# Layer norm, causal cosine attention and a top-two mixture-of-experts feed-forward

A Trainium2 kernel in raw Bass, and a series of changes to it. Each change is traced through the code, then its result is given.

The kernel is written as one instruction stream per engine inside a block, with counting semaphores as the only order between the streams. A first stage normalises the tokens and computes routing scores, and the vector queue turns these into slot numbers for each token and each of its two experts. `attention` then walks the batches through a first and a second half, with scores in PSUM, probabilities in `prob`, values in `v` and results added into `acc`. Between the halves the expert layer runs over tiles of `FT` slots: the pool queue, from the first half on, scatters token rows into `slot_x`, the sync queue loads tiles and stores results to `slot_y`, and gathers bring them back for `combine`. The sync queue stores finished batches of `acc` to `out` and waits for `16 * NB` on `stored` at the end.

## The inputs

The reference program's inputs, by name, type and shape:

~~~text
L0_attn_x: float32 [16, 512, 128]
L0_attn_Wq: float32 [128, 128]
L0_attn_Wk: float32 [128, 128]
L0_attn_Wv: float32 [128, 128]
L0_attn_Wo: float32 [128, 128]
L0_ffn_Wr: float32 [8, 128]
L0_ffn_W1: float32 [8, 512, 128]
L0_ffn_b1: float32 [8, 512]
L0_ffn_W2: float32 [8, 128, 512]
L0_ffn_b2: float32 [8, 128]
~~~

## The kernel

This version passes the check below. Parts that the changes do not touch are left out, as marked.

~~~python
from contextlib import ExitStack
import concourse.bass as bass
from concourse import mybir
P = 128
ALU = mybir.AluOpType
ACT = mybir.ActivationFunctionType
AX = mybir.AxisListType
F32 = mybir.dt.float32
F16 = mybir.dt.float16
I32 = mybir.dt.int32
def build(nc, x, Wq, Wk, Wv, Wo, Wr, W1, b1, W2_, b2, out):
    NB, N, D = x.shape
    E, M, _ = W1.shape
    H, DH = 16, D // 16
    TB = N // P
    T = NB * TB
    QH, NQ = 4, H // 4
    MC = M // P
    TOPK = 2
    FJ = 2
    FT = FJ * P
    FSH = FT.bit_length() - 1
    FFN_TILES = (TOPK * NB * N + E * (FT - 1)) // FT
    SLOTS = FFN_TILES * FT
    HALF = NB // 2
    EARLY = (TOPK * HALF * N - E * (FT - 1) + FT - 1) // FT
    COVER = (TOPK * HALF * N + E * (FT - 1)) // FT
    BACK0 = COVER + 7
    MOVES = TB * TOPK
    SCALE, NORM_EPS, LN_EPS = 8.0, 1e-12, 1e-5
    UP = 64.0
    NQK = 2 * H
    WV0, WEND = E + 2 * D, E + 3 * D
    B1C, W2C, B2C = M, M + MC, 2 * M + MC
    WX = B2C + D
    ST = 4 * TB
    SELECT = 11
    UN = 5
    UW = 1024
    PARTS = [(0, 0, P, P, N - P), (0, 0, 0, 0, P), (1, 1, P, P, N - P), (3, 1, 0, 3 * P, P), (2, 4, 0, 2 * P, 2 * P)]
    KEPT = [0, 2, 1, 3, 4]
    VW = 2 * DH + 2
    with ExitStack() as ctx:
        def sb(name, shape, dt=F32):
            return ctx.enter_context(nc.sbuf_tensor(name, shape, dt))
        def sem(name):
            return ctx.enter_context(nc.semaphore(name))
        def sems(names):
            return [sem(n) for n in names.split()]
        def pair(name):
            return [sem(f"{name}{s}") for s in range(2)]
        def dram(name, shape, dt=F32):
            return nc.dram_tensor(name, shape, dt).ap()
# ... lines 54 to 96 left out
        counts = sb("counts", [P, 2, E])
        upto = sb("upto", [P, 4, E])
        ends = sb("ends", [P, 3, E])
        begins = sb("begins", [P, 3, E])
        jumps = sb("jumps", [P, 2, E])
        tile_at = sb("tile_at", [P, 1])
        weight = sb("weight", [P, 3 * E])
# ... lines 104 to 112 left out
        rnb = sb("rnb", [P, TB, NQK])
        qn = sb("qn", [P, NQK, DH])
        dup = sb("dup", [P, TB, 2, H, 4 * DH], F16)
        qks = sb("qks", [P, 2, 2, NQ, N], F16)
        vn = sb("vn", [P, TB * H, DH])
        v = sb("v", [P, TB * H, VW])
        rs = sb("rs", [P, TB, QH, 2])
        turn = sb("turn", [P, 3 * N])
        osb = turn[:, 0:N]
        on = turn[:, N:2 * N].rearrange("p (t d) -> p t d", t=TB)
        ot = turn[:, 2 * N:3 * N]
        later = turn[:, 0:T * E * T * E // P // 2].bitcast(F16).rearrange("p (c t e) -> p c t e", t=T, e=E)
        idx = sb("idx", [P, 2, TB, TOPK], I32)
        rows = sb("rows", [P, 2, TOPK, TB, D])
        mine = rows[:, 0, 1].rearrange("p t (u e) -> p (t u) e", e=E)
        place = rows[:, 1, 1].rearrange("p t (u e) -> p (t u) e", e=E)
        flat_rows = rows[:].rearrange("p a c t d -> p (a c t d)")
        half_sums = flat_rows[:, 0:512].rearrange("p (t h d) -> p t h d", t=TB, h=NQK)
        quarter_sums = flat_rows[:, 512:768].rearrange("p (t h d) -> p t h d", t=TB, h=NQK)
        sums = flat_rows[:, 1024:1280].rearrange("p (s t h) -> p s t h", s=2, t=TB)
        flat_xs = xs[:].rearrange("p a s t d -> p (a s t d)")
        xg = flat_xs[:, 0:2 * FT].rearrange("p (s j d) -> p s j d", s=2, j=FJ)
        xgt = flat_xs[:, 2 * FT:4 * FT].rearrange("p (s n) -> p s n", s=2)
        ys = flat_xs[:, 4 * FT:6 * FT].rearrange("p (s j d) -> p s j d", s=2, j=FJ)
        hs = flat_prob[:, 0:2 * MC * FT].rearrange("p (s c n) -> p s c n", s=2, c=MC)
        ws = flat_prob[:, 2 * MC * FT:2 * MC * FT + 2 * WX].rearrange("p (s w) -> p s w", s=2)
        assert 2 * MC * FT + 2 * WX <= UN * UW and D == P and NB * TB * E == 512
        psum = ctx.enter_context(nc.psum_tensor("psum", [P, 8, 512], F32))
        score = [psum[:, 2 * s:2 * s + 2, :].rearrange("p a b -> p (a b)") for s in range(2)]
        ps_o, ps_pa, ps_pc = psum[:, 4, :], psum[:, 5, :], psum[:, 7, :]
        made, zero_made = sems("made zero_made")
# ... lines 144 to 154 left out
        pick_ready, picked, plan_ready = sems("pick_ready picked plan_ready")
        xt_in, proj_done, rn_done, qn_done, proj_evac = sems("xt_in proj_done rn_done qn_done proj_evac")
        hi_done, dup_done = sems("hi_done dup_done")
        qk_turned = [sem(f"qk_turned{t}") for t in range(TB)]
        scored, exp_done, masked, masked2 = sems("scored exp_done masked masked2")
        v_ready, pv_done, o_evac, otr_done = sems("v_ready pv_done o_evac otr_done")
        rs_done, norm_done, ontr_done, ot_ready = sems("rs_done norm_done ontr_done ot_ready")
        outp_done, added, idx_ready, combined, stored = sems("outp_done added idx_ready combined stored")
        rows_in, moved, xg_in, y_out = pair("rows_in"), pair("moved"), pair("xg_in"), pair("y_out")
        xgtr_done, xgt_ready, w1_ready, w2_ready, hid_done = sems("xgtr_done xgt_ready w1_ready w2_ready hid_done")
        gelu_done, y_done, ys_ready = sems("gelu_done y_done ys_ready")
        block = ctx.enter_context(nc.Block())
        def some(count):
            return not isinstance(count, int) or count > 0
        def counted_by(eng, count):
            return count if isinstance(count, int) else eng.to_reg(count)
        def known(i, value):
            return isinstance(i, int) and i == value
        def at(i, n=1):
            return slice(i, i + n) if isinstance(i, int) else bass.ds(i, n)
        def batch_rows(t, b):
            return t.rearrange("b (t p) d -> p (b t) d", p=P)[:, at(TB * b, TB), :]
        def batch_cols(b):
            return xn_cols.rearrange("b d n -> d b n")[:, at(b), :].rearrange("d b n -> d (b n)")
        def tile_rows(t, k):
            return t.rearrange("(u p) d -> p u d", p=P)[:, at(FJ * k, FJ), :]
# ... lines 181 to 188 left out
        def attention(eng, body, between):
            for b in range(3):
                body(b, b % 2)
            with eng.Fori(1, HALF // 2 - 1) as i:
                body(2 * i + 1, 1)
                body(2 * i + 2, 0)
            body(HALF - 1, 1)
            between()
            body(HALF, 0, second=True)
            with eng.Fori(HALF // 2, NB // 2 - 2) as i:
                body(2 * i + 1, 1, second=True)
                body(2 * i + 2, 0, second=True)
            body(NB - 3, 1, second=True)
            body(NB - 2, 0, second=True)
            body(NB - 1, 1, second=True, last=True)
# ... lines 204 to 212 left out
        def _(sp):
            def load_x(i, par):
                for s in range(2):
                    if some(2 * i + s - 3):
                        sp.wait_ge(xn_ready, 2 * i + s - 3)
                    sp.dma_start(xs[:, par, s], batch_rows(x, 2 * i + s)).then_inc(xs_in[par][s], 16)
# ... lines 219 to 232 left out
            def step(i, par, j):
                if not known(i, 0):
                    store(i - 1, 1 - par)
                load_weights(i)
                if not (known(i, NB // 2 - 2) or known(i, NB // 2 - 1)):
                    load_x(i + 2, par)
            load_x(0, 0)
            sp.dma_start(wall[:, 0:E], Wr.rearrange("e d -> d e"), allow_slow_non_contiguous=True).then_inc(w_in, 16)
            sp.dma_start(wall[:, E:E + D], Wq).then_inc(w_in, 16)
            sp.dma_start(wall[:, E + D:WV0], Wk).then_inc(w_in, 16)
# ... lines 243 to 246 left out
            def load_xt(b):
                if some(TB * b):
                    sp.wait_ge(proj_done, TB * b)
                sp.dma_start(xt[:], batch_cols(b)).then_inc(xt_in, 16)
# ... lines 251 to 264 left out
            def load_rows(m, j):
                if some(8 * MOVES * (m - j)):
                    sp.wait_ge(moved[j], 8 * MOVES * (m - j))
                sp.dma_start(rows[:, j, 0], batch_rows(xn_rows, m)).then_inc(rows_in[j], 16)
            sp.wait_ge(norms_ready, NB)
            load_rows(0, 0)
# ... lines 271 to 289 left out
            def load_acc(first, tiles):
                acc_rows = x.rearrange("b (t p) d -> p (b t) d", p=P)
                sp.dma_start(acc[:, first:first + tiles, :], acc_rows[:, first:first + tiles, :]).then_inc(acc_in, 16)
            load_acc(0, T // 2)
            def store_out(m):
                sp.wait_ge(added, m + 1)
                sp.dma_start(batch_rows(out, m), acc[:, at(TB * m, TB), :]).then_inc(stored, 16)
            def body(b, par, second=False, last=False):
                if not last:
                    for t in range(TB):
                        turn_qk(b + 1, t, 1 - par)
                if not (last or known(b, HALF - 1)):
                    if not known(b, NB - 2):
                        load_xt(b + 2)
                if not second:
                    if not known(b, 0):
                        load_rows(b + 1, 1 - par)
                else:
                    if not known(b, HALF):
                        count = counted_by(sp, MOVES * (b - 1))
                        sp.wait_ge(made, 1)
                        sp.wait_ge(combined, count)
                        store_out(b - HALF - 1)
                        store_out(b - 2)
            def load_tile(k, s):
                if some(k - 1):
                    sp.wait_ge(xgtr_done, k - 1)
                sp.dma_start(xg[:, s], tile_rows(slot_x, k)).then_inc(xg_in[s], 16)
            def store_tile(k, s):
                sp.wait_ge(ys_ready, k + 1)
                sp.dma_start(tile_rows(slot_y, k), ys[:, s]).then_inc(y_out[s], 16)
            def between():
                for j in range(2):
                    sp.wait_ge(moved[j], 8 * MOVES * HALF)
                for k in range(3):
                    load_tile(k, k % 2)
                load_rows(HALF + 1, 1)
                def step(k, s):
                    if isinstance(k, int) and k + 3 == EARLY:
                        for j in range(2):
                            sp.wait_ge(moved[j], 8 * MOVES * NB)
                    if not isinstance(k, int) or k + 3 < FFN_TILES:
                        load_tile(k + 3, 1 - s)
                    if not known(k, 0):
                        store_tile(k - 1, 1 - s)
                    if known(k, 3):
                        load_xt(HALF + 1)
                    if isinstance(k, int) and k < 4:
                        load_acc(T // 2 + T // 8 * k, T // 8)
                    if isinstance(k, int) and k % 3 == 1 and HALF + 1 + k // 3 < NB and k > 3:
                        load_rows(HALF + 1 + k // 3, (HALF + 1 + k // 3) % 2)
                for k in range(2 * ((EARLY - 1) // 2)):
                    step(k, k % 2)
                with sp.Fori((EARLY - 1) // 2, FFN_TILES // 2 - 1) as i:
                    step(2 * i, 0)
                    step(2 * i + 1, 1)
                for k in range(2 * (FFN_TILES // 2 - 1), FFN_TILES):
                    step(k, k % 2)
                store_tile(FFN_TILES - 1, (FFN_TILES - 1) % 2)
            attention(sp, body, between)
            sp.wait_ge(combined, MOVES * NB)
            store_out(NB - 2)
            store_out(NB - 1)
            sp.wait_ge(stored, 16 * NB)
        @block.gpsimd
        def _(pool):
            pool.memset(zeros[:], 0.0).then_inc(zero_made, 1)
            pool.memset(identf[:], 1.0)
            pool.memset(identh[:], 1.0)
            pool.memset(before[:], 1.0)
            pool.memset(causal[:], 1.0)
            pool.memset(v[:], 0.0)
            pool.iota(consti[:, 0:E], pattern=[[-1, E]], base=E, channel_multiplier=0)
            pool.iota(consti[:, E:], pattern=[[1, 1]], base=0, channel_multiplier=FT)
            pool.memset(upto[:], 0.0)
            pool.memset(weight[:], 1.0)
            pool.memset(ones[:], 1.0).then_inc(made, 1)
# ... lines 367 to 370 left out
            pool.affine_select(out=before[:], in_=before[:], compare_op=ALU.is_gt, fill=0.0, base=0,
                               pattern=[[1, P]], channel_multiplier=-1)
            pool.affine_select(out=causal[:], in_=causal[:], compare_op=ALU.is_ge, fill=0.0, base=0,
                               pattern=[[1, P]], channel_multiplier=-1).then_inc(made, 1)
            pool.tensor_copy(back[:], consti[:, 0:E])
# ... lines 376 to 406 left out
            def step(i, par, j):
                if not known(i, 0):
                    sum_squares(i - 1)
            stage_a(pool, step)
            sum_squares(NB // 2 - 1)
            def move(m, j, o, back, early=False):
                if o == 0:
                    before_it = 8 * MOVES * ((NB + m if back else m) - j)
                    if some(before_it):
                        pool.wait_ge(moved[j], before_it)
                    pool.tensor_copy(idx[:, j], slots[:, at(TB * m, TB), :]).then_inc(idx_ready, 1)
                    count = counted_by(pool, (NB + m if back else m) + 1)
                    pool.wait_ge(made, 1)
                    pool.wait_ge(idx_ready, count)
                    if back:
                        count = counted_by(pool, MOVES * (m - 1))
                        pool.wait_ge(made, 1)
                        if some(count):
                            pool.wait_ge(combined, count)
                    else:
                        count = counted_by(pool, 8 * (m - j) + 16)
                        pool.wait_ge(made, 1)
                        pool.wait_ge(rows_in[j], count)
                t, c = o // TOPK, o % TOPK
                done = slot_y[0:COVER * FT, :] if early else slot_y
                where = bass.IndirectOffsetOnAxis(ap=idx[:, j, t, c:c + 1], axis=0)
                if back:
                    pool.indirect_dma_start(rows[:, j, c, t, :], None, done, where).then_inc(moved[j], 16)
                else:
                    pool.indirect_dma_start(slot_x, where, rows[:, j, 0, t, :], None).then_inc(moved[j], 16)
            def exps_done(count):
                count = counted_by(pool, count)
                pool.wait_ge(made, 1)
                pool.wait_ge(exp_done, count)
            def mask_inner(n, w, u):
                exps_done(UN * n + u + 1)
                p = prob[:, w % 2, KEPT[u], :].rearrange("p (r a c) -> p r a c", r=2, c=P)[:, :, 0:2]
                pool.affine_select(out=p, in_=p, compare_op=ALU.is_ge, fill=0.0, base=0,
                                   pattern=[[0, 2], [0, 2], [1, P]], channel_multiplier=-1).then_inc(masked, 1)
            def mask_first(n, w):
                exps_done(UN * n + 3)
                p = prob[:, w % 2, 0:2, :].rearrange("p u (r c) -> p (u r) c", r=2)[:, :, 0:P]
                pool.affine_select(out=p, in_=p, compare_op=ALU.is_ge, fill=0.0, base=0,
                                   pattern=[[0, QH], [1, P]], channel_multiplier=-1).then_inc(masked, 1)
            def body(b, par, second=False, last=False):
# ... lines 452 to 454 left out
                for w in range(NQ):
                    n = NQ * b + w
                    for half in range(2):
                        if half == 0:
                            mask_inner(n, w, 1)
                        else:
                            mask_first(n, w)
                            mask_inner(n, w, 3)
# ... lines 463 to 467 left out
                        if known(b, 0):
                            order = [], [], [], [0, 1], [2, 3], [4, 5], [6], [7]
                        if last:
                            order = [0, 1], [2, 3], [4, 5], [6, 7], [], [], [], []
                        for o in order[slot]:
                            move(b, par, o, second)
            def between():
                with pool.Fori(HALF // 2, NB // 2) as i:
                    for j in range(2):
                        for o in range(MOVES):
                            move(2 * i + j, j, o, False)
                for s in range(2):
                    pool.wait_ge(y_out[s], 16 * ((COVER + 1 - s) // 2))
                for j in range(2):
                    for o in range(MOVES):
                        move(j, j, o, True, early=True)
                with pool.Fori(1, HALF // 2) as i:
                    for j in range(2):
                        for o in range(MOVES):
                            move(2 * i + j, j, o, True, early=True)
            attention(pool, body, between)
        @block.scalar
        def _(act):
            def deviation(i):
                for s in range(2):
                    act.wait_ge(mv_ready, 2 * i + s + 1)
                    act.activation(std[:, s], mv[:, s, :, 1], ACT.Sqrt).then_inc(std_ready, 1)
            def squares(i, s):
                for t in range(TB):
                    tile = TB * (2 * i + s) + t
                    if t == 0 and some(2 * i + s - 1):
                        act.wait_ge(ss_ready, 2 * i + s - 1)
                    act.wait_ge(joint_done, tile + 1)
                    act.activation(sq[:, s, t, :], psum[:, 2 + t, E:WV0], ACT.Square)
                    act.copy(logits[:, at(tile), :], psum[:, 2 + t, 0:E].rearrange("p (a e) -> p a e", a=1))\
                        .then_inc(sq_ready, 1)
            def roots(i):
                for s in range(2):
                    act.wait_ge(ss_ready, 2 * i + s + 1)
                    act.activation(norms[:, at(TB * (2 * i + s), TB), :], sums[:, s], ACT.Sqrt, scale=1.0 / UP ** 2)\
                        .then_inc(norms_ready, 1)
# ... lines 509 to 533 left out
            def copy_o(k):
                act.wait_ge(pv_done, 2 * k + 2)
                if some(k):
                    act.wait_ge(otr_done, k)
                act.copy(osb, ps_o).then_inc(o_evac, 1)
# ... lines 539 to 559 left out
            def between():
                copy_o(2 * HALF - 1)
                act.wait_ge(selected, T // ST)
                act.activation(gapx[:, 0, :], gap[:], ACT.Exp).then_inc(gap_exp, 1)
                expert_tiles(act, gelus)
# ... lines 565 to 567 left out
        def _(pe):
            pe.wait_ge(made, 2)
            def joint(i, par):
                for s in range(2):
                    pe.wait_ge(xts_ready, 2 * i + s + 1)
                    for t in range(TB):
                        tile = TB * (2 * i + s) + t
                        if some(tile - TB + 1):
                            pe.wait_ge(sq_ready, tile - TB + 1)
                        pe.matmul(psum[:, 2 + t, 0:WV0], xts[:, par, s, t * P:(t + 1) * P], wall[:, 0:WV0],
                                  start=True, stop=True).then_inc(joint_done, 1)
            def step(i, par, j):
                for s in range(2):
# ... lines 581 to 599 left out
            stage_a(pe, step)
            def project(b, t):
                tile = TB * b + t
                if t == 0:
                    pe.wait_ge(xt_in, 16 * (b + 1))
                    if some(b - 2):
                        pe.wait_ge(added, b - 2)
                if not known(b, 0):
                    pe.wait_ge(proj_evac, tile - 1)
                bank = psum[:, t, :] if known(b, 0) else psum[:, 5 + t % 2, :]
                pe.matmul(bank[:, 0:3 * D], xt[:, t * P:(t + 1) * P], wall[:, E:WEND],
                          start=True, stop=True).then_inc(proj_done, 1)
            pairs = v[:].rearrange("p (m j) x -> p m (j x)", j=2)
            def scores(b, par, w, u):
                n = NQ * b + w
                if w == 0 and u == 0:
                    for t in range(TB):
                        pe.wait_ge(qk_turned[t], 16 * (b + 1))
                if some(UN * n + u - 1):
                    pe.wait_ge(exp_done, UN * n + u - 1)
                s = score[(w + u) % 2]
                q = 2 * (w // 2) + u // 2
                if u == 4:
                    parts = [(2 * (w // 2) + ch, 2, ch * 2 * P, 2 * P, 2 * P) for ch in range(2)]
                elif u % 2 == 0:
                    parts = [(q, 0, 0, 0, N)]
                else:
                    parts = [(q, 1, P, P, N - P), (q, 3, 0, 3 * P, P)]
                for q, kt, col, first, cols in parts:
                    for r in range(2):
                        g = 64 * r + 32 * (w % 2)
                        mm = pe.matmul(s[:, r * N + col:r * N + col + cols], qks[g:g + 32, par, 1, q, kt * P:(kt + 1) * P],
                                       qks[g:g + 32, par, 0, q, first:first + cols], start=True, stop=True)
                mm.then_inc(scored, 1)
            def weigh(b, w, parts):
                n, odd = NQ * b + w, w % 2
                for i in parts:
                    kt, slot, col, first, cols = PARTS[i]
                    if i == 0:
                        if not odd and some(2 * b + w // 2):
                            pe.wait_ge(o_evac, 2 * b + w // 2)
                        pe.wait_ge(exp_done, UN * n + 3)
                    if i == 1:
                        pe.wait_ge(masked, 3 * n + 2)
                    if i == 2:
                        pe.wait_ge(masked, 3 * n + 3)
                    if i == 4:
                        pe.wait_ge(masked2, n + 1)
                    for g in range(QH):
                        ch, r = g // 2, g % 2
                        u = slot if slot == 4 else slot + 2 * ch
                        c = r * N + col + (ch * cols if slot == 4 else 0)
                        pair = QH * (w // 2) + g
                        lhs = pairs[:, kt * H // 2 + pair, odd * (DH + 1):odd * (DH + 1) + VW]
                        mm = pe.matmul(ps_o[32 * g:32 * g + VW, first:first + cols], lhs,
                                       prob[:, w % 2, KEPT[u], c:c + cols], start=(i == 0 and not odd),
                                       stop=(i == 4 and odd == 1), skip_group_check=True)
                if parts[-1] == 4:
                    mm.then_inc(pv_done, 1)
            def turn_o(k):
                pe.wait_ge(o_evac, k + 1)
                for t in range(TB):
                    mm = pe.transpose(ps_pc[:, t * P:(t + 1) * P], osb[:, t * P:(t + 1) * P], identf[:])
                mm.then_inc(otr_done, 1)
            def turn_on(b):
                pe.wait_ge(norm_done, 2 * (b + 1))
                for t in range(TB):
                    mm = pe.transpose(ps_pc[:, t * P:(t + 1) * P], on[:, t, :], identf[:])
                mm.then_inc(ontr_done, 1)
            def out_project(b, projected):
                pe.wait_ge(ot_ready, b + 1)
                pe.wait_ge(proj_evac, projected)
                for t in range(TB):
                    mm = pe.matmul(ps_pa[:, t * D:(t + 1) * D], ot[:, t * P:(t + 1) * P], wo[:],
                                   start=True, stop=True)
                mm.then_inc(outp_done, 1)
# ... lines 676 to 699 left out
            mm.then_inc(counted, 1)
            pe.matmul(ps_pc, before[:], flat_both, start=True, stop=False)
            for c in range(T * E // P):
                mm = pe.matmul(ps_pc, totals[:, c, :], later[:, c].rearrange("p t e -> p (t e)"),
                               start=False, stop=(c == T * E // P - 1))
            mm.then_inc(placed, 1)
            pe.wait_ge(bt_ready, 1)
            pe.wait_ge(v_ready, 1)
            def body(b, par, second=False, last=False):
                if known(b, HALF):
                    pe.wait_ge(gelu_done, MC * FFN_TILES)
                    pe.wait_ge(ys_ready, FFN_TILES)
                for w in range(NQ):
                    weighs = not (w == 0 and (known(b, 0) or known(b, HALF)))
                    before_this = (b, w - 1) if w else (b - 1, NQ - 1)
                    scores(b, par, w, 0)
                    if w == 1 and not known(b, 0):
# ... lines 717 to 719 left out
                    elif w == 3:
                        if some(2 * b):
                            pe.wait_ge(norm_done, 2 * b)
                        if some(b):
                            pe.wait_ge(ot_ready, b)
                        else:
                            pe.wait_ge(plan_ready, 1)
                        turn_o(2 * b)
                    if known(b, 0) and w == 1:
                        pe.wait_ge(pick_ready, 1)
                        pe.matmul(ps_pc[:, 0:FFN_TILES], pick[:], identh[:, 0:FFN_TILES], start=True, stop=True)\
                            .then_inc(picked, 1)
                    scores(b, par, w, 1)
                    if weighs:
                        if w == 1:
                            pe.wait_ge(v_ready, b + 1)
                            if known(b, 0):
                                pe.wait_ge(routed, 1)
                        weigh(*before_this, [0])
                    scores(b, par, w, 2)
                    if weighs:
                        weigh(*before_this, [1, 2])
                    if not last:
                        if w == 0:
                            project(b + 1, 0)
                        elif w == 2:
                            project(b + 1, 3)
                    if w == 3 and not known(b, 0):
                        out_project(b - 1, TB * (b + 1) if last else TB * (b + 2))
                    scores(b, par, w, 3)
                    if weighs:
                        weigh(*before_this, [3, 4])
                    if w == 1 and not known(b, 0):
                        turn_on(b - 1)
                    scores(b, par, w, 4)
                    if not last:
                        if w == 0:
                            project(b + 1, 1)
                        elif w == 1:
                            project(b + 1, 2)
            def between():
                weigh(HALF - 1, NQ - 1, range(5))
                pe.wait_ge(o_evac, 2 * HALF)
                pe.wait_ge(proj_evac, TB * (HALF + 1))
                pe.wait_ge(norm_done, 2 * HALF - 1)
                pe.wait_ge(added, HALF - 1)
                def turn_x(k, s):
                    pe.wait_ge(xg_in[s], 8 * (k - s) + 16)
                    if some(k - 1):
                        pe.wait_ge(xgt_ready, k - 1)
                    for j in range(FJ):
                        mm = pe.transpose(psum[:, 4 + s, j * P:(j + 1) * P], xg[:, s, j, :], identf[:])
                    mm.then_inc(xgtr_done, 1)
                def hidden(k, s):
                    pe.wait_ge(xgt_ready, k + 1)
                    pe.wait_ge(w1_ready, k + 1)
                    if some(MC * (k - 1)):
                        pe.wait_ge(gelu_done, MC * (k - 1))
                    for c in range(MC):
                        mm = pe.matmul(psum[:, 2 * s + c // 2, (c % 2) * FT:(c % 2 + 1) * FT],
                                       ws[:, s, c * P:(c + 1) * P], xgt[:, s, :], start=True, stop=True)
                        if c % 2:
                            mm.then_inc(hid_done, 1)
                def outputs(k, s):
                    pe.wait_ge(w2_ready, k + 1)
                    pe.wait_ge(gelu_done, MC * (k + 1))
                    if some(k - 1):
                        pe.wait_ge(ys_ready, k - 1)
                    for j in range(FJ):
                        for c in range(MC):
                            mm = pe.matmul(psum[:, 6 + s, j * D:(j + 1) * D], hs[:, s, c, j * P:(j + 1) * P],
                                           ws[:, s, W2C + c * D:W2C + (c + 1) * D],
                                           start=(c == 0), stop=(c == MC - 1))
                    mm.then_inc(y_done, 1)
                turn_x(0, 0)
                def step(k, s):
                    if not isinstance(k, int) or k + 1 < FFN_TILES:
                        turn_x(k + 1, 1 - s)
                    hidden(k, s)
                    if not known(k, 0):
                        outputs(k - 1, 1 - s)
                expert_tiles(pe, step)
                outputs(FFN_TILES - 1, (FFN_TILES - 1) % 2)
# ... lines 803 to 810 left out
        def _(dve):
            back_t = back[:].rearrange("p (a e) -> p a e", a=1).broadcast_to([P, ST, E])
            def by_expert(ap):
                return ap.rearrange("p (t a) -> p t a", a=1).broadcast_to([P, ST, E])
            def select(h, c):
# ... lines 816 to 829 left out
                dve.wait_ge(sel, k + 2)
                dve.tensor_tensor(mark[:], mark[:], back_t, ALU.mult).then_inc(sel, 1)
                dve.wait_ge(sel, k + 3)
                dve.tensor_reduce(rank[:, c], mark[:], AX.X, ALU.max).then_inc(sel, 1)
# ... lines 834 to 836 left out
                if c == 0:
                    dve.scalar_tensor_tensor(out=spent[:], in0=hot[:, 0, tiles, :], scalar=-3.0e38, in1=src,
                                             op0=ALU.mult, op1=ALU.add).then_inc(sel, 1)
                else:
                    dve.tensor_tensor(both[:, tiles, :], hot[:, 0, tiles, :], hot[:, 1, tiles, :], ALU.add)
                    dve.tensor_tensor(gap[:, tiles], top[:, 1], top[:, 0], ALU.subtract).then_inc(selected, 1)
            def statistics(i, par, j):
# ... lines 844 to 859 left out
                for s in range(2):
                    dve.wait_ge(r_step, 2 * i + 2)
                    if some(2 * i + s - 1):
                        dve.wait_ge(std_ready, 2 * i + s - 1)
                    dve.tensor_scalar(mv[:, s, :, 1], mv[:, s, :, 1], LN_EPS, None, ALU.add).then_inc(mv_ready, 1)
            def normalise(i, par):
                for s in range(2):
# ... lines 867 to 897 left out
            def next_step():
                nonlocal steps
                steps += 1
                return steps
            def prepare(b, t):
                tile = TB * b + t
                if t == 0:
# ... lines 905 to 911 left out
                    if some(b):
                        dve.wait_ge(v_ready, b)
                dve.wait_ge(proj_done, tile + 1)
                if some(tile):
# ... lines 916 to 922 left out
                dve.tensor_copy(vn[:, t * H:(t + 1) * H, :], bank[:, 2 * D:3 * D].rearrange("p (h d) -> p h d", d=DH))\
                    .then_inc(proj_evac, 1)
                dve.wait_ge(qn_done, tile + 1)
                q_to = dup[:, t, 0].rearrange("p h (a b d) -> p h a b d", a=2, b=2)
                k_to = dup[:, t, 1].rearrange("p h (a b d) -> p h a b d", a=2, b=2)
                def twice(ap):
                    return ap.rearrange("p h (a d) -> p h a d", a=1).broadcast_to([P, H, 2, DH])
# ... lines 930 to 935 left out
            def copy_v(b):
                dve.wait_ge(proj_evac, TB * (b + 1))
                if some(NQ * b):
                    dve.wait_ge(pv_done, NQ * b)
                dve.tensor_copy(v[:, :, 0:DH], vn[:]).then_inc(v_ready, 1)
            select(T // ST - 2, 1)
            dve.wait_ge(norms_ready, 1)
# ... lines 943 to 954 left out
            dve.wait_ge(counted, 2)
            def stepped(ins):
                ins.then_inc(r_step, 1)
                dve.wait_ge(r_step, next_step())
# ... lines 959 to 966 left out
            while shift < E:
                stepped(dve.tensor_tensor(cnt[:, level + 1, :, E:], cnt[:, level, :, E:],
                                          cnt[:, level, :, E - shift:2 * E - shift], ALU.add))
                level, shift = level + 1, 2 * shift
            running = cnt[:, level, :, E:]
            whole, part = running[:, 0, E - 1:E], running[:, 1, E - 1:E]
            dve.tensor_copy(ends[:, 0], running[:, 0])
            dve.tensor_scalar(ends[:, 1], running[:, 1], whole, None, ALU.add)
            stepped(dve.tensor_scalar(ends[:, 2], running[:, 2], whole, part, ALU.add, ALU.add))
            dve.tensor_tensor(begins[:], ends[:], sizes, ALU.subtract)
            dve.tensor_scalar(lastf[:, 1], counts[:, 1], 0.0, None, ALU.is_gt)
            dve.tensor_scalar(mark[:, 0, :], sizes[:, 1], 0.0, None, ALU.is_gt)
            dve.tensor_scalar(mark[:, 1, :], sizes[:, 2], 0.0, None, ALU.is_gt)
            stepped(dve.tensor_tensor(lastf[:, 0], ends[:, 1], ends[:, 0], ALU.subtract))
            dve.tensor_tensor(begins[:], begins[:], upto[:, 0:3], ALU.subtract)
            stepped(dve.tensor_tensor(lastf[:, 0], lastf[:, 0], mark[:, 0, :], ALU.mult))
            dve.tensor_tensor(jumps[:], begins[:, 1:3], begins[:, 0:2], ALU.subtract)
            stepped(dve.tensor_tensor(lastf[:, 0], lastf[:, 0], ends[:, 0], ALU.add))
            stepped(dve.tensor_tensor(lastf[:, 2], ends[:, 2], lastf[:, 0], ALU.subtract))
            stepped(dve.tensor_tensor(lastf[:, 2], lastf[:, 2], mark[:, 1, :], ALU.mult))
            stepped(dve.tensor_tensor(lastf[:, 0], lastf[:, 0], lastf[:, 2], ALU.add))
            stepped(dve.tensor_scalar(lastf[:, 0], lastf[:, 0], 1.0 / FT, -1.0, ALU.mult, ALU.add))
            stepped(dve.tensor_tensor(lastf[:, 2], lastf[:, 0], back[:], ALU.add))
            stepped(dve.scalar_tensor_tensor(out=lastf[:, 3], in0=lastf[:, 2], scalar=-float(FFN_TILES + E),
                                             in1=lastf[:, 1], op0=ALU.add, op1=ALU.mult))
            dve.scalar_tensor_tensor(out=last_i[:], in0=lastf[:, 3], scalar=float(FFN_TILES + E), in1=back[:],
                                     op0=ALU.add, op1=ALU.subtract).then_inc(lasts_ready, 1)
            dve.wait_ge(placed, 1)
            dve.wait_ge(norms_ready, NB)
            for h in range(2):
                some_tiles = slice(h * T // 2, (h + 1) * T // 2)
                ranks = ps_pc.rearrange("p (t e) -> p t e", e=E)[:, some_tiles, :]
                def of_half(ap):
                    return ap[:, h:h + 1, :].broadcast_to([P, T // 2, E])
                dve.tensor_tensor(logits[:, some_tiles, :], ranks, of_half(upto[:, 1:3]), ALU.is_ge)
                stepped(dve.tensor_tensor(place[:, some_tiles, :], ranks, of_half(begins), ALU.add))
                stepped(dve.tensor_tensor(logits[:, some_tiles, :], logits[:, some_tiles, :], of_half(jumps), ALU.mult))
                stepped(dve.tensor_tensor(place[:, some_tiles, :], place[:, some_tiles, :], logits[:, some_tiles, :],
                                          ALU.add))
            for c in range(TOPK):
                dve.tensor_tensor(mine, hot[:, c], place, ALU.mult).then_inc(r_step, 1)
                dve.wait_ge(r_step, next_step())
                with nc.allow_low_precision(reason="one number that isn't zero, and whole"):
                    dve.tensor_reduce(slots[:, :, c], mine, AX.X, ALU.add).then_inc(r_step, 1)
                dve.wait_ge(r_step, next_step())
            dve.memset(ps_o, 0.0).then_inc(r_step, 1)
            dve.wait_ge(r_step, next_step())
            dve.sem_inc(routed, 1)
            stepped(dve.tensor_scalar(past[:], ends[:].rearrange("p c e -> p (c e)"), tile_at[:], None, ALU.is_le))
            stepped(dve.tensor_tensor(past[:], past[:], weight[:], ALU.mult))
            stepped(dve.tensor_reduce(expert[:], past[:], AX.X, ALU.add))
            dve.tensor_scalar(pick[:], ones[:], expert[:], None, ALU.mult).then_inc(pick_ready, 1)
            def write_plan():
                dve.wait_ge(picked, 1)
                dve.tensor_copy(tile_i[:], ps_pc[:, 0:FFN_TILES]).then_inc(plan_ready, 1)
            def mask2(n, q):
                dve.wait_ge(exp_done, UN * (n + 1))
                p = prob[:, q % 2, QH, :].rearrange("p (g c) -> p g c", g=QH)[:, :, 0:P]
                dve.tensor_tensor(p, p, causal[:].rearrange("p (a c) -> p a c", a=1).broadcast_to([P, QH, P]), ALU.mult)\
                    .then_inc(masked2, 1)
            def divide(k, half):
# ... lines 1028 to 1034 left out
                dve.tensor_tensor(to, o[:, :, :, 0:VW].rearrange("p t c (j y) -> p t c j y", j=2)[:, :, :, :, 0:DH],
                                  rs[:].rearrange("p t c (j a) -> p t c j a", a=1).broadcast_to([P, TB, QH, 2, DH]),
                                  ALU.mult).then_inc(norm_done, 1)
            def add_attention(b, combines):
                dve.wait_ge(outp_done, b + 1)
# ... lines 1040 to 1045 left out
            def combine(m, j, part):
                for o in part:
                    c, t = o // TB, o % TB
                    if o == part[0]:
                        count = counted_by(dve, 8 * MOVES * (NB + m - j) + 16 * MOVES)
                        dve.wait_ge(made, 1)
                        dve.wait_ge(moved[j], count)
                    if c:
                        count = counted_by(dve, MOVES * m + o - TB + 1)
# ... lines 1055 to 1058 left out
                    dve.scalar_tensor_tensor(out=a, in0=r, scalar=gate[:, c, at(TB * m + t)], in1=a,
                                             op0=ALU.mult, op1=ALU.add).then_inc(combined, 1)
            def body(b, par, second=False, last=False):
                for w in range(NQ):
# ... lines 1063 to 1096 left out
            def between():
                mask2(NQ * HALF - 1, NQ - 1)
                dve.wait_ge(gap_exp, 1)
                dve.tensor_scalar(gapx[:, 1], gapx[:, 0], 1.0, None, ALU.add).then_inc(r_step, 1)
                dve.wait_ge(r_step, next_step())
                dve.reciprocal(gate[:, 0], gapx[:, 1]).then_inc(r_step, 1)
                dve.wait_ge(r_step, next_step())
                dve.tensor_tensor(gate[:, 1], gate[:, 0], gapx[:, 0], ALU.mult).then_inc(r_step, 1)
                dve.wait_ge(r_step, next_step())
                dve.wait_ge(b2_in, 16)
# ... lines 1107 to 1116 left out
                def copy_w2(k, s, e):
                    if some(k - 1):
                        dve.wait_ge(y_done, k - 1)
                        dve.wait_ge(ys_ready, k - 1)
                    dve.tensor_copy(ws[:, s:s + 1, W2C:WX], wexp[:, at(e), W2C:WX]).then_inc(w2_ready, 1)
                def copy_x(k, s):
                    dve.wait_ge(xgtr_done, k + 1)
                    if some(2 * (k - 1)):
                        dve.wait_ge(hid_done, 2 * (k - 1))
                    dve.tensor_copy(xgt[:, s, :], psum[:, 4 + s, 0:FT]).then_inc(xgt_ready, 1)
                def copy_y(k, s):
                    dve.wait_ge(y_done, k + 1)
# ... lines 1129 to 1167 left out
_INS = ["L0_attn_x", "L0_attn_Wq", "L0_attn_Wk", "L0_attn_Wv", "L0_attn_Wo", "L0_ffn_Wr", "L0_ffn_W1", "L0_ffn_b1",
        "L0_ffn_W2", "L0_ffn_b2"]
def kernel(**inputs):
# ... lines 1171 to 1175 left out
    for name in _INS:
        a = _np.ascontiguousarray(inputs[name])
        arrays[f"in_{name}"] = a
        args.append(nc.dram_tensor(f"in_{name}", a.shape, mybir.dt.from_np(a.dtype), kind="ExternalInput").ap())
    shape = arrays["in_L0_attn_x"].shape
    args.append(nc.dram_tensor("out_0", shape, F32, kind="ExternalOutput").ap())
# ... lines 1182 to 1185 left out
~~~

## The check

Each version is built for the chip and then run in the instruction-level simulator with its race detector on. The run must end, and the outputs must be finite and agree with the reference within bounds. A version can fail by a data race (a PSUM bank conflict among them), a semaphore race, a deadlock, NaN or inf, wrong values, a read of memory that it has not written, or a refusal by the build. The simulator fills memory that was never written with NaN and refuses most reads of bytes that still belong to an earlier tile.

## Change 1, to the kernel above

~~~diff
--- before.py
+++ after.py
@@ -125,6 +125,7 @@
         idx = sb("idx", [P, 2, TB, TOPK], I32)
         rows = sb("rows", [P, 2, TOPK, TB, D])
         mine = rows[:, 0, 1].rearrange("p t (u e) -> p (t u) e", e=E)
+        over = rows[:, 0, 0].rearrange("p t (u e) -> p (t u) e", e=E)
         place = rows[:, 1, 1].rearrange("p t (u e) -> p (t u) e", e=E)
         flat_rows = rows[:].rearrange("p a c t d -> p (a c t d)")
         half_sums = flat_rows[:, 0:512].rearrange("p (t h d) -> p t h d", t=TB, h=NQK)
@@ -310,7 +311,8 @@
                         sp.wait_ge(made, 1)
                         sp.wait_ge(combined, count)
                         store_out(b - HALF - 1)
-                        store_out(b - 2)
+                        if not known(b, HALF + 1):
+                            store_out(b - 2)
             def load_tile(k, s):
                 if some(k - 1):
                     sp.wait_ge(xgtr_done, k - 1)
@@ -348,6 +350,7 @@
                 store_tile(FFN_TILES - 1, (FFN_TILES - 1) % 2)
             attention(sp, body, between)
             sp.wait_ge(combined, MOVES * NB)
+            store_out(HALF - 1)
             store_out(NB - 2)
             store_out(NB - 1)
             sp.wait_ge(stored, 16 * NB)
@@ -998,10 +1001,10 @@
                 ranks = ps_pc.rearrange("p (t e) -> p t e", e=E)[:, some_tiles, :]
                 def of_half(ap):
                     return ap[:, h:h + 1, :].broadcast_to([P, T // 2, E])
-                dve.tensor_tensor(logits[:, some_tiles, :], ranks, of_half(upto[:, 1:3]), ALU.is_ge)
+                dve.tensor_tensor(over[:, some_tiles, :], ranks, of_half(upto[:, 1:3]), ALU.is_ge)
                 stepped(dve.tensor_tensor(place[:, some_tiles, :], ranks, of_half(begins), ALU.add))
-                stepped(dve.tensor_tensor(logits[:, some_tiles, :], logits[:, some_tiles, :], of_half(jumps), ALU.mult))
-                stepped(dve.tensor_tensor(place[:, some_tiles, :], place[:, some_tiles, :], logits[:, some_tiles, :],
+                stepped(dve.tensor_tensor(over[:, some_tiles, :], over[:, some_tiles, :], of_half(jumps), ALU.mult))
+                stepped(dve.tensor_tensor(place[:, some_tiles, :], place[:, some_tiles, :], over[:, some_tiles, :],
                                           ALU.add))
             for c in range(TOPK):
                 dve.tensor_tensor(mine, hot[:, c], place, ALU.mult).then_inc(r_step, 1)
~~~

The change keeps the routing comparison in `over`, a view of `rows[:, 0, 0]`, instead of `logits`, and guards one `store_out(b - 2)` while adding `store_out(HALF - 1)` at the end. Two things are to be checked: whether the last use of `over` is ordered against `load_rows(0, 0)`, and whether batch `HALF - 1` is stored exactly once.

`over` is the whole of `rows[:, 0, 0]`. The sync queue runs `sp.wait_ge(norms_ready, NB)` and then `load_rows(0, 0)`; there `8 * MOVES * (m - j)` is 0, so no wait on `moved` is issued and the DMA writes `rows[:, 0, 0]`. The vector queue passes `dve.wait_ge(placed, 1)` and `dve.wait_ge(norms_ready, NB)`, then writes `over` with `ALU.is_ge`. Both queues start from the same count of `norms_ready`. The vector queue does not wait on `rows_in[0]` here, and the load does not wait for these vector instructions. Two unordered writers share these bytes: the DMA can replace the comparison before the multiply by `jumps`, or the comparison can replace token rows that `move` scatters. This is a data race.

Batch `HALF - 1` is a second fault. `attention` passes `HALF + 1` as `2 * i + 1` from `eng.Fori`, which is no int, so `known` is false and `store_out(b - 2)` still stores it. The tail stores it again, giving `NB + 1` stores against `16 * NB`. Routing precedes every store, so the race on `rows` is met first.

Verdict: it fails with a data race.

Result: the version failed with a data race.

~~~text
RaceCondition: Single-core race (core 0)
WRITE(rows) without proper synchronization with prior op WRITE(rows) that updates rows_in0 to 16, but this WRITE only waited on rows_in0 >= 0. The prior op is SDMA packets on HWDGE queue of SP (qSPDynamicHW) engines 0,1,2,3,4,5,6,7,8,9,10,11,12,13,14,15 (#73 on engine 0).
Prior Instruction I-192 :  SP DMACopy wait:S[norms_ready]>=16 out=[dt.float32@rows_set:[[2048, 128], [128, 4], [1, 128]]] in=[dt.float32@xn_rows_set:[[128, 128], [16384, 4], [1, 128]]] queue=qSPDynamicHW mode=Copy oob_is_err=True cce_op=AluOpType.bypass single_packet=False ant_dge_precooked=True  update:S[rows_in0]+=16
[cut]
~~~

## Change 2, to the kernel above

~~~diff
--- before.py
+++ after.py
@@ -428,10 +428,9 @@
                         pool.wait_ge(made, 1)
                         pool.wait_ge(rows_in[j], count)
                 t, c = o // TOPK, o % TOPK
-                done = slot_y[0:COVER * FT, :] if early else slot_y
                 where = bass.IndirectOffsetOnAxis(ap=idx[:, j, t, c:c + 1], axis=0)
                 if back:
-                    pool.indirect_dma_start(rows[:, j, c, t, :], None, done, where).then_inc(moved[j], 16)
+                    pool.indirect_dma_start(rows[:, j, c, t, :], None, slot_y, where).then_inc(moved[j], 16)
                 else:
                     pool.indirect_dma_start(slot_x, where, rows[:, j, 0, t, :], None).then_inc(moved[j], 16)
             def exps_done(count):
@@ -480,11 +479,11 @@
                     pool.wait_ge(y_out[s], 16 * ((COVER + 1 - s) // 2))
                 for j in range(2):
                     for o in range(MOVES):
-                        move(j, j, o, True, early=True)
+                        move(j, j, o, True)
                 with pool.Fori(1, HALF // 2) as i:
                     for j in range(2):
                         for o in range(MOVES):
-                            move(2 * i + j, j, o, True, early=True)
+                            move(2 * i + j, j, o, True)
             attention(pool, body, between)
         @block.scalar
         def _(act):
~~~

The change makes the early gathers in `move` name all of `slot_y` as their source instead of its first `COVER * FT` rows. Two things are to be checked: whether no `store_tile` can write a part of `slot_y` that an early gather names while it is in flight, and whether the waits on `y_out` cover every row the indices select.

`store_tile(k, s)` writes `tile_rows(slot_y, k)`, the 256 rows from `256 * k`. While early gathers run, the sync queue may be storing tiles from `COVER` on, which the wider source now names. What a gather reads is set by `where`, one row of axis 0 per partition; the old slice began at row 0, so each index picks the same bytes. Early moves have `m` below `HALF`, placed in the `h` = 0 pass: rank plus `begins[:, 0]`, and from `upto[:, 1]` on also `jumps[:, 0]`. These are the first two of three regions, and `COVER` allows for `TOPK * HALF * N` rows plus `FT - 1` of rounding for each of `E` experts. `sizes` is filled in lines left out, but the old slice already relied on this bound: the rows read lie below `COVER * FT`, the rows being stored at or above it.

The pool waits for `16 * ((COVER + 1 - s) // 2)` on `y_out[s]`: the even tiles below `COVER` for `s` = 0, the odd ones for `s` = 1, at 16 per store. Together they cover every selected row. The indices, destinations and waits on `moved` and `combined` are untouched.

Verdict: it passes the check.

Result: the version passed the check.

## Change 3, to the kernel above

~~~diff
--- before.py
+++ after.py
@@ -732,7 +732,7 @@
                     scores(b, par, w, 1)
                     if weighs:
                         if w == 1:
-                            pe.wait_ge(v_ready, b + 1)
+                            pe.wait_ge(proj_evac, TB * (b + 1))
                             if known(b, 0):
                                 pe.wait_ge(routed, 1)
                         weigh(*before_this, [0])
@@ -740,8 +740,8 @@
                     if weighs:
                         weigh(*before_this, [1, 2])
                     if not last:
-                        if w == 0:
-                            project(b + 1, 0)
+                        if w == 1:
+                            project(b + 1, 1)
                         elif w == 2:
                             project(b + 1, 3)
                     if w == 3 and not known(b, 0):
@@ -754,7 +754,7 @@
                     scores(b, par, w, 4)
                     if not last:
                         if w == 0:
-                            project(b + 1, 1)
+                            project(b + 1, 0)
                         elif w == 1:
                             project(b + 1, 2)
             def between():
~~~

The change makes the tensor queue wait on `proj_evac` instead of `v_ready` before `weigh` at `w == 1`, and issues `project(b + 1, 0)` and `project(b + 1, 1)` later. Two things are to be checked: whether `copy_v(b)` has finished writing `v` before `weigh` reads it, and whether the new `project` order lets every wait between the tensor and vector queues be met.

At `w == 1`, `weigh` for `(b, 0)` reads `v` through `pairs`. The vector queue fills `v` in `copy_v(b)`: it waits for `TB * (b + 1)` on `proj_evac` and `NQ * b` on `pv_done`, copies `vn` into `v[:, :, 0:DH]` and increments `v_ready`. `proj_evac` is incremented by the copy of `bank` into `vn`. The new wait therefore asks for the count that `copy_v(b)` needs before it starts; it shows that `vn` is full and says nothing of `v`.

For `b` = 0 the earlier `pe.wait_ge(v_ready, 1)` covers the read. For `b` = 1, `copy_v(1)` is released at `pv_done` 4, which the tensor queue gives in `weigh` for `(0, 3)` at `w == 0`. The tensor queue goes on through three `scores` calls to part 0 of `(1, 0)`, held there by `proj_evac` at `2 * TB`, `o_evac` at 2 and `exp_done` at `UN * 4 + 3` = 23. None of these counts follows the copy, so the matmul can read `v` while it is being rewritten: a data race.

The `project` calls keep the order 0, 1, 2, 3, and all precede `out_project` at `w == 3`. They add no order between `copy_v` and that read.

Verdict: it fails with a data race.

Result: the version failed with a data race.

~~~text
RaceCondition: Single-core race (core 0)
READ(v) without proper synchronization with prior op WRITE(v) which is DVE instruction #386, but this READ is only synchronized with DVE instructions through #385.
Prior Instruction I-8152 : DVE TensorCopy wait:S[pv_done]>=4 out=[dt.float32@v_set:[[1152, 128], [18, 64], [1, 8]]] in=[dt.float32@vn_set:[[512, 128], [1, 512]]]  update:S[v_ready]++1
Current Instruction I-4402 :  PE Matmult wait:S[exp_done]>=23 out=[dt.float32@psum_set+2176:[[4096, 18], [1, 384]]] in=[dt.float32@prob_set+128:[[10240, 128], [1, 384]], dt.float32@v_set:[[1152, 128], [1, 18]]] start_tensor_calc=True stop_tensor_calc=False tile_size=(128, 32) tile_position=(0, 0) 
~~~
